# A change to a kernel

A Trainium2 kernel in Tile for eight cores. Each change is traced through the code before it is run; then its result is given, and at the end why.

## The inputs

From the reference program:

~~~python
kernel_name = 'mk_seq_postln_d1_jaxref_r4_1df04d'
~~~

The reference program's inputs, by name, type and shape, before any split over the cores:

~~~text
L0_attn_hidden: bfloat16 [8, 2048, 256]
L0_attn_Wk: bfloat16 [256, 256]
L0_attn_Wv: bfloat16 [256, 256]
L0_attn_Wr: bfloat16 [256, 256]
L0_attn_Wo: bfloat16 [256, 256]
L0_attn_time_decay: bfloat16 [256]
L0_attn_time_first: bfloat16 [256]
L0_attn_time_mix_key: bfloat16 [256]
L0_attn_time_mix_value: bfloat16 [256]
L0_attn_time_mix_receptance: bfloat16 [256]
L0_ffn_ln1_g: bfloat16 [256]
L0_ffn_ln1_b: bfloat16 [256]
L0_ffn_w1: bfloat16 [1024, 256]
L0_ffn_b1: bfloat16 [1024]
L0_ffn_ln2_g: bfloat16 [1024]
L0_ffn_ln2_b: bfloat16 [1024]
L0_ffn_w2: bfloat16 [256, 1024]
L0_ffn_b2: bfloat16 [256]
~~~

## The kernel

This version passes the check below.

~~~python
from concourse import mybir
from concourse.masks import make_identity
F32 = mybir.dt.float32
BF = mybir.dt.bfloat16
AF = mybir.ActivationFunctionType
OP = mybir.AluOpType
AX = mybir.AxisListType
ENG = mybir.EngineType
P = 128
T = 2048
D = 256
HF = 1024
C = 512
NCH = T // C
JT = C // P
EPS = 1e-5
NEG = -1e38
def input_shard_spec():
    return {"L0_attn_hidden": (("core_a", "core_b", "hbm"), None, None)}
def kernel(tc, ins, outs):
    nc = tc.nc
    out = outs[0]
    x = ins["L0_attn_hidden"]
    V, S, G, PE = nc.vector, nc.scalar, nc.gpsimd, nc.tensor
    from contextlib import ExitStack
    with ExitStack() as es:
        cst = es.enter_context(tc.sbuf_pool(name="cst", bufs=1))
        wk = es.enter_context(tc.sbuf_pool(name="wk", bufs=2))
        pp = es.enter_context(tc.psum_pool(name="pp", bufs=2))
        def ps(tag):
            return pp.tile([P, 512], F32, name=tag, tag=tag)
        every = [nc.dram_tensor(f"ev{c}", [8, P, JT * D], BF) for c in range(NCH)]
        cc = es.enter_context(
            tc.collective(replica_groups=[list(range(8))], shared_outs=[e[:, :, :] for e in every], sems=NCH)
        )
        es.enter_context(tc.manual_schedule(engines={ENG.Activation}))
        def row(n, k):
            return ins["L0_" + n][:].rearrange("(k p) -> k p", p=P)
        xt = [cst.tile([P, JT, D], BF, name=f"xt{c}") for c in range(NCH)]
        def ldx(c):
            nc.sync.dma_start(out=xt[c][:], in_=x[0, c * C:(c + 1) * C, :].rearrange("(j p) d -> p j d", p=P))
        idb = cst.tile([P, P], BF, name="idb")
        make_identity(nc, idb[:])
        wr_, wk_, wv_, wo_ = (cst.tile([P, 2, D], BF, name=n) for n in ("wr", "wk", "wv", "wo"))
        def ldw(eng, t, n):
            eng.dma_start(out=t[:], in_=ins["L0_attn_" + n][:, :].rearrange("(k p) d -> p k d", p=P))
        vra = cst.tile([10, P], BF, name="vra")
        vrb = cst.tile([28, P], BF, name="vrb")
        off = {}
        r0 = 0
        for n, k in (("attn_time_mix_receptance", 2), ("attn_time_mix_key", 2), ("attn_time_mix_value", 2),
                     ("attn_time_decay", 2), ("attn_time_first", 2)):
            off[n] = r0
            r0 += k
        def ldv(eng, n):
            eng.dma_start(out=vra[off[n]:off[n] + 2, :], in_=row(n, 2))
        w1n = cst.tile([P, 8, D], BF, name="w1n")
        w2n = cst.tile([P, 2, HF], BF, name="w2n")
        b2b = cst.tile([P, D], BF, name="b2b")
        ldx(0)
        ldw(nc.scalar, wk_, "Wk")
        ldv(nc.scalar, "attn_time_mix_key")
        ldv(nc.sync, "attn_time_mix_value")
        ldv(nc.sync, "attn_time_mix_receptance")
        ldv(nc.scalar, "attn_time_decay")
        ldv(nc.scalar, "attn_time_first")
        ldw(nc.scalar, wv_, "Wv")
        nc.sync.dma_start(out=w1n[:], in_=ins["L0_ffn_w1"][:, :].rearrange("(a p) d -> p a d", p=P))
        ldw(nc.sync, wr_, "Wr")
        nc.sync.dma_start(out=w2n[:], in_=ins["L0_ffn_w2"][:, :].rearrange("(a p) f -> p a f", p=P))
        ldx(1)
        r0 = 0
        for n, k in (("ffn_ln1_g", 2), ("ffn_ln1_b", 2), ("ffn_b1", 8), ("ffn_ln2_g", 8), ("ffn_ln2_b", 8)):
            nc.gpsimd.dma_start(out=vrb[r0:r0 + k, :], in_=row(n, k))
            off[n] = 10 + r0
            r0 += k
        ldx(2)
        ldx(3)
        ldw(nc.sync, wo_, "Wo")
        nc.sync.dma_start(out=b2b[:], in_=ins["L0_ffn_b2"][:].rearrange("(o d) -> o d", o=1).broadcast_to([P, D]))
        idf = cst.tile([P, P], F32, name="idf")
        V.tensor_copy(idf[:], idb[:])
        nib = cst.tile([P, P], BF, name="nib")
        V.tensor_scalar(nib[:], idb[:], -1.0, None, op0=OP.mult)
        mhalf = cst.tile([P, JT], F32, name="mhalf")
        V.memset(mhalf[:], -0.5)
        onesf = cst.tile([P, P], F32, name="onesf")
        V.memset(onesf[:], 1.0 / (HF * D))
        onesb = cst.tile([P, P], BF, name="onesb")
        V.memset(onesb[:], 1.0 / HF)
        xT = cst.tile([P, 2, T + 1], BF, name="xT")
        V.memset(xT[:, :, 0:1], 0.0)
        mx = [cst.tile([P, T + 1], BF, name=f"mx{i}") for i in range(2)]
        den = [cst.tile([P, T + 1], BF, name=f"den{i}") for i in range(2)]
        num = [cst.tile([P, T + 1], BF, name=f"num{i}") for i in range(2)]
        for i in range(2):
            V.memset(den[i][:, 0:1], 0.0)
            V.memset(num[i][:, 0:1], 0.0)
        def tload(c, dve=False):
            p = pp.tile([P, 2, C], BF, name="ptr", tag="misc")
            for k in range(2):
                for j in range(JT):
                    PE.transpose(p[:, k, j * P:(j + 1) * P], xt[c][:, j, k * P:(k + 1) * P], idb[:])
            dst = xT[:, :, 1 + c * C:1 + (c + 1) * C]
            if dve:
                V.tensor_copy(dst, p[:])
            else:
                S.copy(dst, p[:])
        tload(0, dve=True)
        vec = cst.tile([P, 38], F32, name="vec")
        vecb = cst.tile([P, 38], BF, name="vecb")
        pva = pp.tile([P, 10], BF, name="pva", tag="misc")
        PE.transpose(pva[:], vra[:], idb[:10, :10])
        V.tensor_copy(vec[:, 0:10], pva[:])
        def vcol(n, i):
            return vec[:, off[n] + i:off[n] + i + 1]
        omt = cst.tile([P, 6], F32, name="omt")
        V.tensor_scalar(omt[:], vec[:, 0:6], -1.0, 1.0, op0=OP.mult, op1=OP.add)
        mtf = cst.tile([P, 2], F32, name="mtf")
        V.tensor_scalar(mtf[:], vec[:, 8:10], 0.0, None, op0=OP.min)
        td = cst.tile([P, 2], F32, name="td")
        S.activation(td[:], vec[:, 6:8], AF.Exp)
        V.tensor_scalar(td[:], td[:], -1.0, None, op0=OP.mult)
        mixw = {}
        for n, q, t in (("k", 1, wk_), ("v", 2, wv_), ("r", 0, wr_)):
            a = cst.tile([P, 2, D], BF, name=f"wa_{n}")
            b = cst.tile([P, 2, D], BF, name=f"wb_{n}")
            for k in range(2):
                V.tensor_scalar(a[:, k, :], t[:, k, :], vec[:, 2 * q + k:2 * q + k + 1], None, op0=OP.mult)
                V.tensor_scalar(b[:, k, :], t[:, k, :], omt[:, 2 * q + k:2 * q + k + 1], None, op0=OP.mult)
            mixw[n] = (a, b)
        def proj(n, c, ct, tag):
            p = ps(tag)
            a, b = mixw[n]
            i = 0
            for w, o in ((a, 1), (b, 0)):
                for k in range(2):
                    PE.matmul(p[:], w[:, k, ct * P:(ct + 1) * P], xT[:, k, o + c * C:o + (c + 1) * C],
                              start=(i == 0), stop=(i == 3))
                    i += 1
            return p
        rg = [cst.tile([P, 2, C], BF, name=f"rg{c}") for c in range(NCH)]
        def gate(c):
            for ct in range(2):
                p = proj("r", c, ct, "misc")
                th = wk.tile([P, C], BF, name="th")
                S.activation(th[:], p[:], AF.Tanh, scale=0.5)
                G.tensor_scalar(rg[c][:, ct, :], th[:], 0.5, 0.5, op0=OP.mult, op1=OP.add)
        def front(c, ct):
            o = c * C
            prev, cur = mx[ct][:, o:o + C], mx[ct][:, 1 + o:1 + o + C]
            k_ps = proj("k", c, ct, "k")
            V.tensor_tensor_scan(cur, td[:, ct:ct + 1].to_broadcast([P, C]), k_ps[:],
                                 mx[ct][:, o:o + 1] if c else NEG, op0=OP.add, op1=OP.max)
            if c == 0:
                V.tensor_scalar(mx[ct][:, 0:1], mx[ct][:, 1:2], mtf[:, ct:ct + 1], None, op0=OP.add)
            PE.matmul(k_ps[:], nib[:], prev, start=False, stop=True, skip_group_check=True)
            a = wk.tile([P, C], BF, name="a", bufs=4)
            V.tensor_tensor(a[:], prev, cur, op=OP.subtract)
            qa = wk.tile([P, C], BF, name="qa", bufs=4)
            V.tensor_scalar(qa[:], k_ps[:], vcol("attn_time_first", ct), 40.0, op0=OP.add, op1=OP.min)
            PE.matmul(k_ps[:], idb[:], a[:], start=False, stop=True, skip_group_check=True)
            return dict(k=k_ps, a=a, qa=qa)
        vs = [cst.tile([P, 2, C], BF, name=f"v{c}") for c in range(NCH)]
        def vload(c):
            for ct in range(2):
                v_ps = proj("v", c, ct, "misc")
                S.copy(vs[c][:, ct, :], v_ps[:])
        def expss(c):
            sc = st[c]
            for ct in range(2):
                q = wk.tile([P, C], BF, name="q")
                S.activation(q[:], sc[ct]["qa"][:], AF.Exp)
                sc[ct]["q"] = q
            for ct in range(2):
                e1 = wk.tile([P, C], F32, name="e1")
                S.activation(e1[:], sc[ct]["a"][:], AF.Exp, bias=td[:, ct:ct + 1])
                sc[ct]["e1"] = e1
            for ct in range(2):
                e2 = wk.tile([P, C], BF, name="e2")
                S.activation(e2[:], sc[ct]["k"][:], AF.Exp)
                sc[ct]["e2"] = e2
            o = c * C
            for ct in range(2):
                e1, e2, q, v = sc[ct]["e1"], sc[ct]["e2"], sc[ct]["q"], vs[c][:, ct, :]
                ev = wk.tile([P, C], BF, name="ev")
                G.tensor_tensor(ev[:], e2[:], v, op=OP.mult)
                V.tensor_tensor_scan(den[ct][:, 1 + o:1 + o + C], e1[:], e2[:], den[ct][:, o:o + 1],
                                     op0=OP.mult, op1=OP.add)
                dq = wk.tile([P, C], BF, name="dq")
                G.tensor_tensor(dq[:], den[ct][:, o:o + C], q[:], op=OP.add)
                V.tensor_tensor_scan(num[ct][:, 1 + o:1 + o + C], e1[:], ev[:], num[ct][:, o:o + 1],
                                     op0=OP.mult, op1=OP.add)
                qv = wk.tile([P, C], BF, name="qv")
                G.tensor_tensor(qv[:], q[:], v, op=OP.mult)
                sc[ct].update(dq=dq, qv=qv)
        def mid(c, ct, st):
            o = c * C
            ld = wk.tile([P, C], F32, name="ld")
            S.activation(ld[:], st["dq"][:], AF.Ln)
            rc = wk.tile([P, C], BF, name="rc")
            S.activation(rc[:], ld[:], AF.Exp, scale=-1.0)
            nq = wk.tile([P, C], BF, name="nq")
            V.tensor_tensor(nq[:], st["qv"][:], num[ct][:, o:o + C], op=OP.add)
            rr0 = wk.tile([P, C], BF, name="rr0")
            V.tensor_tensor(rr0[:], nq[:], rg[c][:, ct, :], op=OP.mult)
            rr = wk.tile([P, C], BF, name="rr", bufs=4)
            V.tensor_tensor(rr[:], rr0[:], rc[:], op=OP.mult)
            st["rr"] = rr
        def rsqrt(y, x, n):
            I32 = mybir.dt.int32
            t = wk.tile([P, 8], F32, name="nt")
            V.tensor_scalar(t[:, 0:n].bitcast(I32), x.bitcast(I32), 1, None, op0=OP.logical_shift_right)
            V.tensor_scalar(y.bitcast(I32), t[:, 0:n].bitcast(I32), -1, 0x5F375A00, op0=OP.mult, op1=OP.add)
            for _ in range(3):
                V.tensor_tensor(t[:, 0:n], y, y, op=OP.mult)
                V.scalar_tensor_tensor(t[:, 0:n], t[:, 0:n], -0.5, x, op0=OP.mult, op1=OP.mult)
                V.scalar_tensor_tensor(y, t[:, 0:n], 1.5, y, op0=OP.add, op1=OP.mult)
        C0 = EPS * EPS / (1.0 + EPS)
        def wo_a(c, sts):
            p0s = []
            mv = wk.tile([P, JT, 2], F32, name="mv")
            for h in range(2):
                p0 = ps("misc")
                for jj in range(2):
                    j = 2 * h + jj
                    sl = p0[:, jj * D:(jj + 1) * D]
                    t0 = 1 + c * C + j * P
                    for k in range(2):
                        PE.matmul(sl[:, k * P:(k + 1) * P], xT[:, k, t0:t0 + P], idb[:], start=(k == 0),
                                  stop=False, skip_group_check=True)
                    for k in range(2):
                        PE.matmul(sl, sts[k]["rr"][:, j * P:(j + 1) * P], wo_[:, k, :], start=False, stop=(k == 1),
                                  skip_group_check=True)
                    bs = wk.tile([P, 6], F32, name="bs")
                    V.bn_stats(bs[:], sl)
                    V.bn_aggr(mv[:, j, :], bs[:])
                p0s.append(p0)
            va = wk.tile([P, 2, JT], F32, name="va")
            V.tensor_scalar(va[:, 0, :], mv[:, :, 1], C0, None, op0=OP.add)
            V.tensor_scalar(va[:, 1, :], mv[:, :, 1], EPS, None, op0=OP.add)
            rr_ = wk.tile([P, 2, JT], F32, name="rr_")
            rsqrt(rr_[:].rearrange("p a b -> p (a b)"), va[:].rearrange("p a b -> p (a b)"), 2 * JT)
            a1, r1 = rr_[:, 0, :], rr_[:, 1, :]
            nb = wk.tile([P, JT], F32, name="nb")
            V.scalar_tensor_tensor(nb[:], mv[:, :, 0], -1.0, a1, op0=OP.mult, op1=OP.mult)
            ra = wk.tile([P, JT], F32, name="ra")
            V.tensor_tensor(ra[:], va[:, 0, :], a1, op=OP.mult)
            V.tensor_tensor(ra[:], ra[:], r1, op=OP.mult)
            return p0s, a1, nb, ra
        def wo_b(c, p0s, a1, nb, ra):
            hn = cst.tile([P, JT, D], BF, name="hn", tag="hn", bufs=2)
            xc = cst.tile([P, JT, D], BF, name="xc", tag="xc", bufs=2)
            hT = cst.tile([P, 2, C], BF, name="hT", tag="hT", bufs=2)
            for j in range(JT):
                S.activation(hn[:, j, :], p0s[j // 2][:, (j % 2) * D:(j % 2 + 1) * D], AF.Identity,
                             bias=nb[:, j:j + 1], scale=a1[:, j:j + 1])
            ph = pp.tile([P, 2, C], BF, name="ph", tag="misc")
            for j in range(JT):
                for k in range(2):
                    PE.transpose(ph[:, k, j * P:(j + 1) * P], hn[:, j, k * P:(k + 1) * P], idb[:])
                G.tensor_scalar(xc[:, j, :], hn[:, j, :], ra[:, j:j + 1], 0.0, op0=OP.mult, op1=OP.add)
                G.tensor_tensor(xc[:, j, :], xc[:, j, :], cd[:], op=OP.add)
            S.copy(hT[:], ph[:])
            return hT, xc
        def ffn1(c, hT):
            g = cst.tile([P, 8, C], BF, name="g", tag="g", bufs=2)
            for f in range(8):
                p = ps("f1")
                for k in range(2):
                    PE.matmul(p[:], w1T[:, k, f * P:(f + 1) * P], hT[:, k, :], start=(k == 0), stop=(k == 1))
                S.activation(g[:, f, :], p[:], AF.Gelu, bias=b1p[:, f:f + 1])
            return g
        def ffn2(c, g, xc):
            y = cst.tile([P, JT, D], BF, name="y", tag="y", bufs=2)
            mv = wk.tile([P, JT, 2], F32, name="mv2")
            for j in range(JT):
                p = ps("f2")
                for f in range(8):
                    gs = g[:, f, j * P:(j + 1) * P]
                    PE.matmul(p[:, 0:D + 2], gs, w2c[:, f, :], start=(f == 0), stop=(f == 7), skip_group_check=True)
                    PE.matmul(p[:, 384:512], gs, gs, start=False, stop=(f == 7), skip_group_check=True)
                dg = wk.tile([P, P], F32, name="dg")
                ss = wk.tile([P, 3], F32, name="ss")
                V.scalar_tensor_tensor(dg[:], p[:, 384:512], HF * EPS, idf[:], op0=OP.add, op1=OP.mult,
                                       accum_out=ss[:, 0:1])
                V.scalar_tensor_tensor(ss[:, 1:2], p[:, D:D + 1], p[:, D + 1:D + 2], ss[:, 0:1], op0=OP.mult, op1=OP.add)
                V.tensor_scalar(ss[:, 2:3], ss[:, 1:2], 0.1 * HF * EPS, None, op0=OP.max)
                c1 = wk.tile([P, 1], F32, name="c1")
                G.tensor_tensor(c1[:], ss[:, 2:3], mhalf[:, 0:1], op=OP.pow)
                V.scalar_tensor_tensor(y[:, j, :], p[:, 0:D], c1[:], xc[:, j, :], op0=OP.mult, op1=OP.add)
                bs = wk.tile([P, 6], F32, name="bs2")
                V.bn_stats(bs[:], y[:, j, :])
                V.bn_aggr(mv[:, j, :], bs[:])
            rs = wk.tile([P, JT], F32, name="rs2")
            va = wk.tile([P, JT], F32, name="va2")
            V.tensor_scalar(va[:], mv[:, :, 1], EPS, None, op0=OP.add)
            G.tensor_tensor(rs[:], va[:], mhalf[:], op=OP.pow)
            nb = wk.tile([P, JT], F32, name="nb2")
            V.scalar_tensor_tensor(nb[:], mv[:, :, 0], -1.0, rs[:], op0=OP.mult, op1=OP.mult)
            ob = cst.tile([P, JT * D], BF, name="ob", tag="ob", bufs=2)
            for j in range(JT):
                G.tensor_scalar(ob[:, j * D:(j + 1) * D], y[:, j, :], rs[:, j:j + 1], nb[:, j:j + 1],
                                op0=OP.mult, op1=OP.add)
            inc = cc.remote_dma_broadcast_einops(every[c][:, :, :], ob[:], remote_sem=cc.sems[c], repeat="R p f -> S R p f")
            return inc
        def store(c, inc):
            cc.wait_inc(cc.sems[c], inc, acquire=[every[c][:, :, :]])
            for r in range(8):
                nc.sync.dma_start(out=out[r, c * C:(c + 1) * C, :].rearrange("(j p) d -> p j d", p=P),
                                  in_=every[c][r, :, :].rearrange("p (j d) -> p j d", j=JT))
        st = {}
        def fronts(c):
            st[c] = [front(c, ct) for ct in range(2)]
        def mids(c):
            for ct in range(2):
                mid(c, ct, st[c][ct])
        S.preload_act_table_set("exp_and_others")
        fronts(0)
        vload(0)
        gate(0)
        am = cst.tile([P, 2], F32, name="am")
        junk = wk.tile([P, 2048], BF, name="junk", tag="ta", bufs=1)
        S.activation(junk[:], w1n[:].rearrange("p a d -> p (a d)"), AF.Abs, accum_out=am[:, 0:1])
        S.activation(junk[:], w2n[:].rearrange("p a d -> p (a d)"), AF.Abs, accum_out=am[:, 1:2])
        expss(0)
        tload(1)
        fronts(1)
        vload(1)
        gate(1)
        S.preload_act_table_set("natural_log_exp_and_others")
        mids(0)
        expss(1)
        wo = {0: wo_a(0, st[0])}
        pvb = pp.tile([P, 28], BF, name="pvb", tag="f2")
        PE.transpose(pvb[:], vrb[:], idb[:28, :28])
        V.tensor_copy(vec[:, 10:38], pvb[:])
        V.tensor_copy(vecb[:, 10:38], pvb[:])
        pm = pp.tile([P, 2], F32, name="pm", tag="f2")
        PE.matmul(pm[:], onesf[:], am[:], start=True, stop=True)
        mean = cst.tile([P, 2], F32, name="mean")
        V.tensor_scalar(mean[:], pm[:], 1e-5, None, op0=OP.max)
        isc = cst.tile([P, 2], F32, name="isc")
        V.reciprocal(isc[:], mean[:])
        cmp_ = []
        for i, w in enumerate((w1n, w2n)):
            wf = w[:].rearrange("p a d -> p (a d)")
            a = cst.tile([P, 2048], BF, name="cpa", tag=f"cpa{i}")
            V.tensor_scalar(a[:], wf, isc[:, i:i + 1], 0.5, op0=OP.mult, op1=OP.is_gt)
            b = cst.tile([P, 2048], BF, name="cpb", tag=f"cpb{i}")
            V.tensor_scalar(b[:], wf, isc[:, i:i + 1], -0.5, op0=OP.mult, op1=OP.is_lt)
            cmp_.append((a, b))
        def tern_t(i, dst, src):
            a, b = cmp_[i]
            PE.matmul(dst, a[:, src:src + P], idb[:], start=False, stop=False, skip_group_check=True)
            PE.matmul(dst, b[:, src:src + P], nib[:], start=False, stop=True, skip_group_check=True)
        w1r = cst.tile([P, 2, HF], BF, name="w1r")
        w2r = cst.tile([P, 8, D], BF, name="w2r")
        zb = cst.tile([P, 512], BF, name="zb")
        V.memset(zb[:], 0.0)
        def evac(dst, p, i):
            if i % 2:
                V.tensor_copy(dst, p)
            else:
                S.copy(dst, p)
        for k in range(2):
            for h in range(2):
                p = ps("f2")
                PE.matmul(p[:], idb[:], zb[:], start=True, stop=True, skip_group_check=True)
                for a in range(4):
                    tern_t(0, p[:, a * P:(a + 1) * P], (4 * h + a) * D + k * P)
                evac(w1r[:, k, h * 512:(h + 1) * 512], p[:], k + h)
        for h in range(4):
            p = ps("f2")
            PE.matmul(p[:], idb[:], zb[:], start=True, stop=True, skip_group_check=True)
            for a in range(2):
                for k in range(2):
                    tern_t(1, p[:, a * D + k * P:a * D + (k + 1) * P], k * HF + (2 * h + a) * P)
            evac(w2r[:, 2 * h:2 * h + 2, :].rearrange("p a d -> p (a d)"), p[:], h)
        w1T = cst.tile([P, 2, HF], BF, name="w1T")
        gs1 = cst.tile([P, 2], F32, name="gs1")
        V.tensor_scalar(gs1[:], vec[:, off["ffn_ln1_g"]:off["ffn_ln1_g"] + 2], mean[:, 0:1], (1.0 + EPS) ** -0.5,
                        op0=OP.mult, op1=OP.mult)
        for k in range(2):
            V.tensor_scalar(w1T[:, k, :], w1r[:, k, :], gs1[:, k:k + 1], None, op0=OP.mult)
        pb = pp.tile([P, 8], F32, name="pb", tag="f2")
        ob1 = off["ffn_ln1_b"]
        for f in range(8):
            for k in range(2):
                PE.matmul(pb[:, f:f + 1], w1r[:, k, f * P:(f + 1) * P], vecb[:, ob1 + k:ob1 + k + 1],
                          start=(k == 0), stop=(k == 1))
        b1p = cst.tile([P, 8], F32, name="b1p")
        V.scalar_tensor_tensor(b1p[:], pb[:], mean[:, 0:1], vec[:, off["ffn_b1"]:off["ffn_b1"] + 8],
                               op0=OP.mult, op1=OP.add)
        g32 = cst.tile([P, 8], F32, name="g32")
        V.tensor_scalar(g32[:], vec[:, off["ffn_ln2_g"]:off["ffn_ln2_g"] + 8], mean[:, 1:2], float(HF) ** 0.5,
                        op0=OP.mult, op1=OP.mult)
        w2g = cst.tile([P, 8, D], BF, name="w2g")
        for f in range(8):
            G.tensor_scalar(w2g[:, f, :], w2r[:, f, :], g32[:, f:f + 1], 0.0, op0=OP.mult, op1=OP.add)
        pc = pp.tile([P, 2, D], F32, name="pc", tag="f2")
        lb0 = off["ffn_ln2_b"]
        for f in range(8):
            PE.matmul(pc[:, 1, :], vecb[:, lb0 + f:lb0 + f + 1].to_broadcast([P, P]), w2r[:, f, :],
                      start=(f == 0), stop=(f == 7), skip_group_check=True)
        for f in range(8):
            PE.matmul(pc[:, 0, :], onesb[:], w2g[:, f, :], start=(f == 0), stop=(f == 7), skip_group_check=True)
        cd = cst.tile([P, D], BF, name="cd")
        V.scalar_tensor_tensor(cd[:], pc[:, 1, :], mean[:, 1:2], b2b[:], op0=OP.mult, op1=OP.add)
        cb = cst.tile([P, D], F32, name="cb")
        V.tensor_copy(cb[:], pc[:, 0, :])
        w2c = cst.tile([P, 8, D + 2], BF, name="w2c")
        V.memset(w2c[:, :, D:D + 1], float(HF) ** -0.5)
        V.memset(w2c[:, :, D + 1:D + 2], -float(HF) ** -0.5)
        for f in range(8):
            G.tensor_tensor(w2c[:, f, 0:D], w2g[:, f, :], cb[:], op=OP.subtract)
        hx, g, incs = {}, {}, []
        hx[0] = wo_b(0, *wo[0])
        tload(2)
        vload(2)
        fronts(2)
        mids(1)
        expss(2)
        wo[1] = wo_a(1, st[1])
        S.preload_act_table_set("gelu_and_others")
        g[0] = ffn1(0, hx[0][0])
        hx[1] = wo_b(1, *wo[1])
        gate(2)
        tload(3)
        fronts(3)
        vload(3)
        gate(3)
        incs.append(ffn2(0, g[0], hx[0][1]))
        g[1] = ffn1(1, hx[1][0])
        S.preload_act_table_set("natural_log_exp_and_others")
        mids(2)
        expss(3)
        wo[2] = wo_a(2, st[2])
        incs.append(ffn2(1, g[1], hx[1][1]))
        S.preload_act_table_set("gelu_and_others")
        hx[2] = wo_b(2, *wo[2])
        g[2] = ffn1(2, hx[2][0])
        S.preload_act_table_set("natural_log_exp_and_others")
        mids(3)
        wo[3] = wo_a(3, st[3])
        incs.append(ffn2(2, g[2], hx[2][1]))
        S.preload_act_table_set("gelu_and_others")
        hx[3] = wo_b(3, *wo[3])
        g[3] = ffn1(3, hx[3][0])
        incs.append(ffn2(3, g[3], hx[3][1]))
        for c in range(NCH):
            store(c, incs[c])
~~~

## The check

Each version is built for the chip and then run in the instruction-level simulator with its race detector on. The run must end, and the outputs must be finite and agree with the reference within bounds. A version can fail by a data race, a semaphore race, a deadlock, NaN or inf, wrong values, a read of memory that it has not written, or a refusal by the build. The simulator fills memory that was never written with NaN and refuses most reads of bytes that still belong to an earlier tile. Tile gives a tile its slot at its first write; tiles of one tag take their slots in the order in which the code first writes them, while other ready work may be reordered; a deadlock over slots is found when the kernel is built. The race detector takes semaphore waits and drains, with what follows from them, as order. Queue order serves between TensorE's matmuls and transposes, except in the row-tile case below; on another engine it does not order a compute instruction's write after an earlier compute instruction's read, whatever the distance. It also counts as data races, when nothing orders them, two engines on one PSUM bank and 32-partition quadrant, reads included; two matmuls from different row tiles of one tiling mode into one bank and quadrant; and two Pool instructions in which different Q7 cores both read or both write the same 16 partitions, the cores being counted from each operand's start partition. A wait on an engine's compute instruction covers its earlier compute instructions. Most reads of SBUF or PSUM bytes last written under another tensor's name are refused, padding included.

## Change 1, to the kernel above

~~~diff
--- before.py
+++ after.py
@@ -309,29 +309,36 @@
             for r in range(8):
                 nc.sync.dma_start(out=out[r, c * C:(c + 1) * C, :].rearrange("(j p) d -> p j d", p=P),
                                   in_=every[c][r, :, :].rearrange("p (j d) -> p j d", j=JT))
+        S.preload_act_table_set("exp_and_others")
+        am = cst.tile([P, 2], F32, name="am")
+        junk = wk.tile([P, 2048], BF, name="junk", tag="ta", bufs=1)
+        S.activation(junk[:], w1n[:].rearrange("p a d -> p (a d)"), AF.Abs, accum_out=am[:, 0:1])
+        S.activation(junk[:], w2n[:].rearrange("p a d -> p (a d)"), AF.Abs, accum_out=am[:, 1:2])
+        wraw = [cst.tile([P, 2048], BF, name=f"wraw{i}") for i in range(2)]
+        def raw_t():
+            for k in range(2):
+                p = pp.tile([P, HF], BF, name="pw", tag="f1")
+                for a in range(8):
+                    PE.transpose(p[:, a * P:(a + 1) * P], w1n[:, a, k * P:(k + 1) * P], idb[:])
+                S.copy(wraw[0][:, k * HF:(k + 1) * HF], p[:])
+            for h in range(2):
+                p = pp.tile([P, 4, D], BF, name="pw2", tag="f2")
+                for a in range(4):
+                    f = 4 * h + a
+                    for k in range(2):
+                        PE.transpose(p[:, a, k * P:(k + 1) * P], w2n[:, k, f * P:(f + 1) * P], idb[:])
+                S.copy(wraw[1][:, h * HF:(h + 1) * HF], p[:].rearrange("p a d -> p (a d)"))
         st = {}
         def fronts(c):
             st[c] = [front(c, ct) for ct in range(2)]
         def mids(c):
             for ct in range(2):
                 mid(c, ct, st[c][ct])
-        S.preload_act_table_set("exp_and_others")
         fronts(0)
+        raw_t()
         vload(0)
         gate(0)
-        am = cst.tile([P, 2], F32, name="am")
-        junk = wk.tile([P, 2048], BF, name="junk", tag="ta", bufs=1)
-        S.activation(junk[:], w1n[:].rearrange("p a d -> p (a d)"), AF.Abs, accum_out=am[:, 0:1])
-        S.activation(junk[:], w2n[:].rearrange("p a d -> p (a d)"), AF.Abs, accum_out=am[:, 1:2])
         expss(0)
-        tload(1)
-        fronts(1)
-        vload(1)
-        gate(1)
-        S.preload_act_table_set("natural_log_exp_and_others")
-        mids(0)
-        expss(1)
-        wo = {0: wo_a(0, st[0])}
         pvb = pp.tile([P, 28], BF, name="pvb", tag="f2")
         PE.transpose(pvb[:], vrb[:], idb[:28, :28])
         V.tensor_copy(vec[:, 10:38], pvb[:])
@@ -342,45 +349,24 @@
         V.tensor_scalar(mean[:], pm[:], 1e-5, None, op0=OP.max)
         isc = cst.tile([P, 2], F32, name="isc")
         V.reciprocal(isc[:], mean[:])
-        cmp_ = []
-        for i, w in enumerate((w1n, w2n)):
-            wf = w[:].rearrange("p a d -> p (a d)")
-            a = cst.tile([P, 2048], BF, name="cpa", tag=f"cpa{i}")
-            V.tensor_scalar(a[:], wf, isc[:, i:i + 1], 0.5, op0=OP.mult, op1=OP.is_gt)
-            b = cst.tile([P, 2048], BF, name="cpb", tag=f"cpb{i}")
-            V.tensor_scalar(b[:], wf, isc[:, i:i + 1], -0.5, op0=OP.mult, op1=OP.is_lt)
-            cmp_.append((a, b))
-        def tern_t(i, dst, src):
-            a, b = cmp_[i]
-            PE.matmul(dst, a[:, src:src + P], idb[:], start=False, stop=False, skip_group_check=True)
-            PE.matmul(dst, b[:, src:src + P], nib[:], start=False, stop=True, skip_group_check=True)
-        w1r = cst.tile([P, 2, HF], BF, name="w1r")
-        w2r = cst.tile([P, 8, D], BF, name="w2r")
-        zb = cst.tile([P, 512], BF, name="zb")
-        V.memset(zb[:], 0.0)
-        def evac(dst, p, i):
-            if i % 2:
-                V.tensor_copy(dst, p)
-            else:
-                S.copy(dst, p)
-        for k in range(2):
-            for h in range(2):
-                p = ps("f2")
-                PE.matmul(p[:], idb[:], zb[:], start=True, stop=True, skip_group_check=True)
-                for a in range(4):
-                    tern_t(0, p[:, a * P:(a + 1) * P], (4 * h + a) * D + k * P)
-                evac(w1r[:, k, h * 512:(h + 1) * 512], p[:], k + h)
-        for h in range(4):
-            p = ps("f2")
-            PE.matmul(p[:], idb[:], zb[:], start=True, stop=True, skip_group_check=True)
-            for a in range(2):
-                for k in range(2):
-                    tern_t(1, p[:, a * D + k * P:a * D + (k + 1) * P], k * HF + (2 * h + a) * P)
-            evac(w2r[:, 2 * h:2 * h + 2, :].rearrange("p a d -> p (a d)"), p[:], h)
-        w1T = cst.tile([P, 2, HF], BF, name="w1T")
         gs1 = cst.tile([P, 2], F32, name="gs1")
         V.tensor_scalar(gs1[:], vec[:, off["ffn_ln1_g"]:off["ffn_ln1_g"] + 2], mean[:, 0:1], (1.0 + EPS) ** -0.5,
                         op0=OP.mult, op1=OP.mult)
+        g32 = cst.tile([P, 8], F32, name="g32")
+        V.tensor_scalar(g32[:], vec[:, off["ffn_ln2_g"]:off["ffn_ln2_g"] + 8], mean[:, 1:2], float(HF) ** 0.5,
+                        op0=OP.mult, op1=OP.mult)
+        tern = []
+        for i in (1, 0):
+            a = cst.tile([P, 2048], BF, name="cpa", tag=f"cpa{i}")
+            V.tensor_scalar(a[:], wraw[i][:], isc[:, i:i + 1], 0.5, op0=OP.mult, op1=OP.is_gt)
+            b = cst.tile([P, 2048], BF, name="cpb", tag=f"cpb{i}")
+            V.tensor_scalar(b[:], wraw[i][:], isc[:, i:i + 1], -0.5, op0=OP.mult, op1=OP.is_lt)
+            t = cst.tile([P, 2048], BF, name=f"tern{i}")
+            (G if i else V).tensor_tensor(t[:], a[:], b[:], op=OP.subtract)
+            tern.insert(0, t)
+        w1r = tern[0][:].rearrange("p (k f) -> p k f", k=2)
+        w2r = tern[1][:].rearrange("p (f d) -> p f d", f=8)
+        w1T = cst.tile([P, 2, HF], BF, name="w1T")
         for k in range(2):
             V.tensor_scalar(w1T[:, k, :], w1r[:, k, :], gs1[:, k:k + 1], None, op0=OP.mult)
         pb = pp.tile([P, 8], F32, name="pb", tag="f2")
@@ -392,9 +378,6 @@
         b1p = cst.tile([P, 8], F32, name="b1p")
         V.scalar_tensor_tensor(b1p[:], pb[:], mean[:, 0:1], vec[:, off["ffn_b1"]:off["ffn_b1"] + 8],
                                op0=OP.mult, op1=OP.add)
-        g32 = cst.tile([P, 8], F32, name="g32")
-        V.tensor_scalar(g32[:], vec[:, off["ffn_ln2_g"]:off["ffn_ln2_g"] + 8], mean[:, 1:2], float(HF) ** 0.5,
-                        op0=OP.mult, op1=OP.mult)
         w2g = cst.tile([P, 8, D], BF, name="w2g")
         for f in range(8):
             G.tensor_scalar(w2g[:, f, :], w2r[:, f, :], g32[:, f:f + 1], 0.0, op0=OP.mult, op1=OP.add)
@@ -407,45 +390,53 @@
             PE.matmul(pc[:, 0, :], onesb[:], w2g[:, f, :], start=(f == 0), stop=(f == 7), skip_group_check=True)
         cd = cst.tile([P, D], BF, name="cd")
         V.scalar_tensor_tensor(cd[:], pc[:, 1, :], mean[:, 1:2], b2b[:], op0=OP.mult, op1=OP.add)
-        cb = cst.tile([P, D], F32, name="cb")
-        V.tensor_copy(cb[:], pc[:, 0, :])
+        cb = cst.tile([P, 1, D], BF, name="cb")
+        V.tensor_copy(cb[:, 0, :], pc[:, 0, :])
         w2c = cst.tile([P, 8, D + 2], BF, name="w2c")
         V.memset(w2c[:, :, D:D + 1], float(HF) ** -0.5)
         V.memset(w2c[:, :, D + 1:D + 2], -float(HF) ** -0.5)
-        for f in range(8):
-            G.tensor_tensor(w2c[:, f, 0:D], w2g[:, f, :], cb[:], op=OP.subtract)
-        hx, g, incs = {}, {}, []
-        hx[0] = wo_b(0, *wo[0])
+        V.tensor_tensor(w2c[:, :, 0:D], w2g[:], cb[:].to_broadcast([P, 8, D]), op=OP.subtract)
+        hx, g, incs, wo = {}, {}, [], {}
+        def wos(c):
+            with tc.high_priority():
+                wo[c] = wo_a(c, st[c])
+        tload(1)
+        fronts(1)
+        vload(1)
+        gate(1)
+        expss(1)
+        S.preload_act_table_set("natural_log_exp_and_others")
+        mids(0)
+        wos(0)
         tload(2)
         vload(2)
         fronts(2)
         mids(1)
+        hx[0] = wo_b(0, *wo[0])
         expss(2)
-        wo[1] = wo_a(1, st[1])
+        wos(1)
         S.preload_act_table_set("gelu_and_others")
         g[0] = ffn1(0, hx[0][0])
         hx[1] = wo_b(1, *wo[1])
+        tload(3)
+        vload(3)
         gate(2)
-        tload(3)
+        gate(3)
         fronts(3)
-        vload(3)
-        gate(3)
         incs.append(ffn2(0, g[0], hx[0][1]))
         g[1] = ffn1(1, hx[1][0])
         S.preload_act_table_set("natural_log_exp_and_others")
         mids(2)
         expss(3)
-        wo[2] = wo_a(2, st[2])
+        wos(2)
+        hx[2] = wo_b(2, *wo[2])
+        mids(3)
+        wos(3)
+        S.preload_act_table_set("gelu_and_others")
         incs.append(ffn2(1, g[1], hx[1][1]))
-        S.preload_act_table_set("gelu_and_others")
-        hx[2] = wo_b(2, *wo[2])
         g[2] = ffn1(2, hx[2][0])
-        S.preload_act_table_set("natural_log_exp_and_others")
-        mids(3)
-        wo[3] = wo_a(3, st[3])
+        hx[3] = wo_b(3, *wo[3])
         incs.append(ffn2(2, g[2], hx[2][1]))
-        S.preload_act_table_set("gelu_and_others")
-        hx[3] = wo_b(3, *wo[3])
         g[3] = ffn1(3, hx[3][0])
         incs.append(ffn2(3, g[3], hx[3][1]))
         for c in range(NCH):
~~~

### Trace

1. The hunks in order.
   - Setup hunk: `preload_act_table_set("exp_and_others")` moves up, and `am`, `junk` and the two Abs activations move ahead of `fronts(0)`. `wraw` (two [P,2048] BF) is new. `raw_t` transposes w1n and w2n through PSUM tags f1 (`pw`) and f2 (`pw2`).
   - `raw_t()` runs after `fronts(0)`. Chunk 1's front work, `mids(0)` and `wo_a(0)` leave this place.
   - Ternary hunk: the matmul route, `zb`, `evac`, `w1r` and `w2r` go. `tern` tiles come from VectorE and GpSimd, with `w1r`/`w2r` as views. `g32` moves up.
   - `cb` becomes [P,1,D] BF, and the w2c subtraction becomes one VectorE instruction.
   - Main schedule: `wos` wraps `wo_a` in `tc.high_priority()`, and the order of `tload`, `vload`, `fronts`, `mids`, `wo_b`, `gate` changes. Tag misc is shared by ptr, v_ps, the gate's p, p0 and ph.

2. Do the transposes in `raw_t` fit and land properly? `pw` is [128,1024] BF, 2048 bytes, exactly one bank; `pw2` is 4*256*2 = 2048 bytes. Tags misc, k, f1 and f2 at two bufs are eight banks, as before. For k=0, a=0 columns 0:128 are written, for a=7 columns 896:1024. All runs are 128 elements with unit step, so the paired two-byte writes that the Trainium skill describes for PE transposes land at their own addresses. Both `wraw` tiles are filled over 0:2048 before any read.

3. Is the layout right? `wraw[0]` at k*1024 + a*128 holds w1 with d on partitions and f = a*128 + column, which matches `"p (k f)"`. `wraw[1]` at h*1024 + a*256 + k*128 has f tile 4h+a, for h=1, a=3 the offset 1024+768 = 1792 = 7*256, matching `"p (f d)"`. Closed.

4. Ternary values: a is (w*isc > 0.5), b is (w*isc < -0.5), and a - b is in {-1,0,1}, exact in BF. The loop `for i in (1, 0)` with `tern.insert(0, t)` gives t1 first, then [t0, t1], so `tern[0]` is w1. GpSimd handles only SBUF tiles there. Nothing wrong.

5. w2c: the in1 operand is cb broadcast to [P,8,D] in SBUF, the output `w2c[:, :, 0:D]` is written for all eight f, and columns D and D+1 come from the memsets. Rounding cb to BF loses about 2^-9 of a mean that is itself small beside the entries. This is a numerical loosening, not an obvious breach.

6. SBUF: wraw and tern add 16 KiB; w1r, w2r, zb and half of cb remove 9.5 KiB, so 6.5 KiB net. Adding up cst gives about 158 KiB (mx/den/num 24, g 16, cpa/cpb 16, rg and vs 16, xT 8, xt 8, the rest smaller) and wk about 43 KiB, near 201 KiB. The limit is about 208 KiB, so there is space.

7. Tag misc in the new schedule. `wo_a` does `p0 = ps("misc")` for h = 0 and 1, so both misc slots hold p0 tiles. Their readers are `V.bn_stats(bs[:], sl)` and, last, `S.activation(hn[:, j, :], p0s[j // 2]...)` in `wo_b`. Neither slot is released before `wo_b` of the same chunk has run. The question for each chunk is whether a misc tile is first written between `wos(c)` and `wo_b(c)`.

8. Chunk 1: `wos(1)`, preload, `ffn1(0)` (tag f1), `wo_b(1)`. No misc tile lies between. Chunk 2: `wos(2)`, then `wo_b(2)` directly. Chunk 3: `wos(3)`, preload, `ffn2(1)` (f2), `ffn1(2)` (f1), `wo_b(3)`. No misc tile there either. Inside `wo_b`, ph takes a slot only after p0 reads that stand before its S.copy, so it proceeds.

9. Chunk 0: the lines are `wos(0)`, `tload(2)`, `vload(2)`, `fronts(2)`, `mids(1)`, `hx[0] = wo_b(0, *wo[0])`. `tload(2)` writes `ptr` with `tag="misc"`. Slots A and B hold p0 of h=0 and h=1. `PE.transpose(p[:, k, ...])` for chunk 2 therefore needs `S.activation(hn...)` of `wo_b(0)` for j=0 and j=1, which frees slot A.

10. What is the order on ScalarE? `tc.manual_schedule(engines={ENG.Activation})` puts that engine under a written order, and the placed `preload_act_table_set` calls rely on it. `tload(2)` has dve=False, so its consumer is `S.copy(dst, p[:])`, written before the hn activations. The Trainium skill also gives ScalarE's queue as strict FIFO. The copy waits for the transposes, the transposes for slot A, slot A for the hn activations, and these stand behind the copy.

11. Could high priority open the cycle? It covers only `wo_a`, and moving p0 earlier keeps both slots held. Tiles of one tag are first written in code order, so ptr cannot go ahead of p0. `wo_b(0)` is not in the block. The `vload(2)` tiles would meet the same barrier, with `S.copy(vs[c]...)` also before `wo_b(0)`. In the earlier code `wo_b(0)` preceded `tload(2)`, so the p0 slots were free; that order is gone.

12. Other moves: `vec[:, 10:38]` and `vecb` are still written before gs1, g32 and b1p read them. `mids(0)` reads dq, qv, num and rg of chunk 0, written earlier. `tload(1)` to `expss(1)` finish their misc tiles before `wos(0)`. `rr` has four bufs for two live pairs.

13. Weighing: values, layout, PSUM size and SBUF space hold. The cycle in steps 9 to 11 needs no timing: ptr of chunk 2 waits for a slot that only a later ScalarE instruction frees. Slot deadlocks are found when the kernel is built, ahead of any numeric result. The forecast is a deadlock; the remaining doubt is only whether the written order on ScalarE is as strict as its declaration says.

Verdict before the run: it deadlocks (chance of passing: 4 in 100).

### Result

The version deadlocked.

~~~text
concourse.bass_interp.DeadlockException: Deadlock detected!
Tile ptr_591 (needed by I-592, InstMatmult from kernel.py::103) is waiting for a slot of tag 'misc' of pool 'pp' (bufs=2); all of that tag's slots are held by misc_540, misc_555.
If the tiles on a line above must be live at the same time, raise bufs= for their tag or give some of them another tag.
Core 0, ins I-593, InstMatmult from kernel.py::103 deadlocked waiting for instruction I-592, InstMatmult from kernel.py::103 to start in instruction I-593
Core 0, ins I-594, InstMatmult from kernel.py::103 deadlocked waiting for instruction I-592, InstMatmult from kernel.py::103 to start in instruction I-594
Core 0, ins I-596, InstMatmult from kernel.py::103 deadlocked waiting for instruction I-594, InstMatmult from kernels/tile_own_d
~~~

## Trying a fix

Step 9 found it: misc_540 and misc_555 are chunk 0's two p0 tiles, and ptr_591, needed by I-592, is `tload(2)`'s tile; the last line is cut. `wo_b(0)` must precede `tload(2)` on ScalarE, so moving its one line suffices; steps 7 and 8 clear the other chunks.

~~~diff
--- before.py
+++ after.py
@@ -409,9 +409,9 @@
         mids(0)
         wos(0)
+        hx[0] = wo_b(0, *wo[0])
         tload(2)
         vload(2)
         fronts(2)
         mids(1)
-        hx[0] = wo_b(0, *wo[0])
         expss(2)
         wos(1)
~~~

With `wo_b(0)` first, its hn activations free both p0 slots before chunk 2's copy is reached, and `ph` drains before or beside `ptr`. No tile is added, so PSUM and SBUF totals stay. Tags k, dq, g and xc also find their readers in earlier lines or ahead on ScalarE. What remains is the hidden risk: the BF rounding of `cb`, the new ternary route, or a race that the deadlock kept from view. Chance of passing: 88 in 100.

The patched version passed the check.

The run confirms that moving `hx[0] = wo_b(0, *wo[0])` ahead of `tload(2)` cures the stall; the patched version was not run on a chip. The try's "must precede" is too strong: the message itself also offers more bufs or another tag, though the four tags already fill all eight banks, so another buf for misc would have to come out of another tag. The patch gives up one part of the change, chunk 2's loading and fronts and `mids(1)` written ahead of `wo_b(0)`. The other chunks need no mending.

## Why change 1 failed

The rule, from Tile: a tile takes its slot at its first write, and tiles of one tag are first written in code order. When all slots of a tag are held, the next tile therefore needs one whose last reader does not stand behind that tile's own consumer on an engine kept in written order. Before the change `hx[0] = wo_b(0, *wo[0])` stood before `tload(2)`, so the `p0` readers came first.

On a chip. The build stops while the instructions are being ordered, so no program exists and nothing reaches a chip.

The trace in hindsight. The forecast was right, and steps 9 and 10 decided it.

Step 7 is too strong in "Neither slot is released before `wo_b` of the same chunk has run": the first slot frees after the j=0 and j=1 activations inside `wo_b`, as step 9 itself says.

Recounted and holding: 2048 bytes for `pw` and for `pw2`, eight banks, 16 minus 9.5 giving 6.5 KiB, about 158 and 43 KiB.

The result settles step 13's doubt about the strictness of ScalarE's written order, as far as this stall. The BF `cb` of step 5 stays in the patched version, which agrees with the reference within the bounds.

To carry over. When a change reorders calls on a manually scheduled engine, check for each tag, in PSUM or SBUF, whether any tile of that tag is first written between a held tile's first write and its last reader. If all bufs are then held, and that tile's own consumer stands earlier on the same engine than the last reader of every slot that it could take, the order closes a cycle.
